# A change to a kernel

A Trainium2 kernel in raw Bass. Each change is traced through the code before it is run; then its result is given, and at the end why.

## The inputs

The reference program's inputs, by name, type and shape:

~~~text
x: float32 [64, 32, 512]
itok_Bx16_0_63: int32 [64, 16]
itok_B_207_1644: int32 [64]
itok_B_0_7: int32 [64]
itok_B_0_23: int32 [64]
itok_B_4_50: int32 [64]
L0_cond_Wq: float32 [4096, 512]
L0_cond_Wk: float32 [1024, 512]
L0_cond_Wv: float32 [1024, 512]
L0_cond_Wo: float32 [512, 4096]
L0_cond_q_norm_w: float32 [128]
L0_cond_k_norm_w: float32 [128]
L0_cond_k_cache: float32 [64, 32, 8, 128]
L0_cond_v_cache: float32 [64, 32, 8, 128]
L1_cond_W: float32 [512, 512]
L1_cond_Wr: float32 [8, 512]
L1_cond_A: float32 [8, 16, 512]
L1_cond_B: float32 [8, 512, 16]
L2_cond_W: float32 [512, 512]
L2_cond_b: float32 [512]
L2_cond_lora_As: float32 [32, 512, 16]
L2_cond_lora_Bs: float32 [32, 16, 512]
L3_cond_A: float32 [64, 512, 16]
L3_cond_B: float32 [64, 16, 512]
~~~

## The kernel

This version passes the check below. Parts that the changes do not touch are left out, as marked.

~~~python
from contextlib import ExitStack
import numpy as np
import concourse.bass as bass
from concourse import mybir
from concourse.alu_op_type import AluOpType as ALU
ACT = mybir.ActivationFunctionType
AX = mybir.AxisListType
F32 = mybir.dt.float32
F32R = mybir.dt.float32r
I32 = mybir.dt.int32
U32 = mybir.dt.uint32
P = 128
B, S, D = 64, 32, 512
DC = D // P
TOK = B * S
TB = P // S
NT = TOK // P
HQ, HK, HD = 32, 8, 128
REP = HQ // HK
NPP, PSIZE, PAGES = 16, 32, 64
L = NPP * PSIZE
KEYS = L + S
KC = L // P
ROWS = REP * S
# ... lines 25 to 45 left out
def at_least(engine, sem, value):
    if not (isinstance(value, int) and value <= 0):
        engine.wait_ge(sem, value)
def o_start(nc):
    return (nc.sbuf_usable_end - O_BYTES) // 32 * 32
def decoder(nc, x_t, x_rows, w_qkv, wo_t, q_norm_w, k_norm_w, inv_freq, k_pages, v_rows, block_table, seqlens,
            lang, slot2, slot3, w1_t, wr_a_t, b1_rows, w2_t, bias2, a2_rows, b2_rows, b3_rows, a3_rows, out):
    with ExitStack() as whole:
        def sem(name):
            return whole.enter_context(nc.semaphore(name))
        ident = whole.enter_context(nc.sbuf_tensor("ident", [P, P], F32))
        wo_start = nc.sbuf_base
        wo_early = whole.enter_context(nc.sbuf_tensor("wo_early", [P, WO_EARLY, D], F32))
# ... lines 59 to 64 left out
        with ExitStack() as ctx:
            def sb(name, shape, dt=F32):
                return ctx.enter_context(nc.sbuf_tensor(name, shape, dt))
# ... lines 68 to 80 left out
            def load_keys(sp, b, par):
                for i in (0, SLOTS - 1):
                    sp.dma_start(k_t[:, par, i].rearrange("p g n -> p (g n)"),
                                 k_dram[bass.ds(b, 1)].rearrange("b d n -> (b d) n")).then_inc(qk_in[par], 16)
                _, page = nc.values_load_multi_w_load_instructions(
                    pages[0:1, bass.ds(b * NPP, NPP)], engines=[mybir.EngineType.SP], min_val=0,
                    max_val=PAGES - 1, skip_runtime_bounds_check_because="the table names pages of the cache")
                for i in range(NPP):
                    sp.dma_start(k_t[:, par, i + 1].rearrange("p g n -> p (g n)"),
                                 k_pages[bass.ds(page[i], 1)].rearrange("b d n -> (b d) n")).then_inc(qk_in[par], 16)
            def load_queries(sp, b, par):
                sp.dma_start(q_t[:, par].rearrange("p g n -> p (g n)"),
                             q_dram[bass.ds(b, 1)].rearrange("b d n -> (b d) n")).then_inc(qk_in[par], 16)
            def name_values(b, par):
                nc.gpsimd.tensor_add(v_row[:, par], page_row[:, bass.ds(b * KC, KC)],
                                     in_page_i[:, :].broadcast_to([P, KC])).then_inc(v_named, 1)
            def gather_values(pool, par):
                for c in range(KC):
                    pool.indirect_dma_start(
                        out=v_c[:, par, c], out_offset=None, in_=v_rows[:, :],
                        in_offset=bass.IndirectOffsetOnAxis(ap=v_row[:, par, c:c + 1], axis=0)).then_inc(v_in[par], 16)
            stored = [sem("stored0"), sem("stored1")]
            loads = (load_keys, load_queries, name_values, gather_values)
            project(nc, sem, ident, *tables, q_t, k_t, v_c, v_named, wo_early, wo_start, stored, loads, x_t, w_qkv, q_norm_w, k_norm_w,
                    inv_freq, block_table, seqlens, q_dram, k_dram, v_dram)
            attend(nc, sem, ident, *tables, q_t, k_t, v_c, qk_in, v_in, v_named, wo_early, wo_in, stored, o_stored, loads, wo_t,
                   v_dram, o_dram)
        finish(nc, sem, ident, wo_early, wo_start, wo_in, o_stored, o_dram, x_rows, wo_t, lang, slot2, slot3, w1_t, wr_a_t, b1_rows, w2_t, bias2,
               a2_rows, b2_rows, b3_rows, a3_rows, out)
def project(nc, sem, ident, seq_f, pages, page_row, in_page_i, key_index, q_t, k_t, v_c, v_named, wo_early, wo_start, stored, loads,
# ... lines 111 to 114 left out
    with ExitStack() as ctx:
        def sb(name, shape, dt=F32):
            return ctx.enter_context(nc.sbuf_tensor(name, shape, dt))
        def part(buffer, start, shape, dt=F32):
            names = " ".join(f"d{i}" for i in range(len(shape) - 1))
            sizes = {f"d{i}": n for i, n in enumerate(shape[1:])}
# ... lines 121 to 145 left out
        x_hi = nc.alloc_sbuf_tensor_at("x_hi", [P, DC, TOK], F32R, offset=wo_start)
# ... lines 147 to 159 left out
        flip = [ctx.enter_context(nc.psum_tensor(f"flip{i}", [P, SLICE], F32)) for i in range(2)]
# ... lines 161 to 169 left out
        x_in = [sem("x_in0"), sem("x_in1")]
# ... lines 171 to 196 left out
        def over_pairs(engine, emit):
            emit(0, "q", None)
            with engine.Fori(1, NQ // 2) as p:
# ... lines 200 to 202 left out
        with nc.Block() as block:
            @block.sync
            def _(sp):
# ... lines 206 to 208 left out
                sp.dma_start(x_raw[:, 0], x_t[0]).then_inc(x_in[0], 16)
# ... lines 210 to 212 left out
                sp.dma_start(x_raw[:, 1], x_t[1]).then_inc(x_in[1], 16)
                sp.dma_start(w_raw[:, 1], w_qkv[1]).then_inc(w_in[1], 16)
                for q in range(2, NT // QUARTER):
                    sp.wait_ge(x_split, X_DONE[q - 2])
                    sp.dma_start(x_raw[:, q % 2], x_t[q]).then_inc(x_in[q % 2], 16)
# ... lines 218 to 228 left out
                def emit(p, kind, before):
                    for par in range(2):
                        s = p * 2 + par
                        if kind != "v":
                            sp.wait_ge(w_split, DC * s + DC)
                            sp.dma_start(w_raw[:, par], w_qkv[bass.ds(s + 2, 1)].rearrange("a p c n -> (a p) c n")
                                         if not isinstance(s, int) else w_qkv[s + 2]).then_inc(w_in[par], 16)
                        for g in range(NT // QUARTER):
# ... lines 237 to 243 left out
                            else:
# ... lines 245 to 247 left out
                                dst = to[b0:b0 + QUARTER * TB, :, bass.ds(n * HS * S, HS * S)]
# ... lines 249 to 254 left out
            def _(pool):
                nc.gpsimd.memset(ident[:, :], 0.0).then_inc(ident_done, 1)
                pool.wait_ge(ident_done, 1)
                nc.gpsimd.affine_select(out=ident[:, :], in_=ident[:, :], compare_op=ALU.not_equal, fill=1.0,
# ... lines 259 to 281 left out
                def emit(p, kind, before):
                    for j in range(PS):
# ... lines 284 to 287 left out
                        if splits and t == 3:
                            pool.wait_ge(w_in[1 - par], 16 * p + 16 if par == 0 else 16 * p + 32)
                            at_least(pool, mm_done, NT * (s - 1))
                        lag = kind if j >= 2 else before
                        if lag in ("q", "k"):
                            m, i = n - 2, j % 2
                            pool.wait_ge(drained, m + 1)
                            at_least(pool, roped_done, m - 1)
                            cr = crossed[lag]
                            for lo, hi in ((0, HALF), (HALF, 0)):
                                last = nc.gpsimd.tensor_mul(
                                    part_c[:, i, :, lo:lo + HALF], normed[:, i, :, hi:hi + HALF],
                                    cr[:, (j - 2) % NT, lo:lo + HALF].unsqueeze(1).broadcast_to([P, HS, HALF]))
                            last.then_inc(crossed_done, 1)
# ... lines 302 to 311 left out
            def _(act):
                def upper(k):
                    cols, q, raw = piece(k)
                    act.wait_ge(x_in[q % 2], 16 * (q // 2 + 1))
# ... lines 316 to 326 left out
                def emit(p, kind, before):
                    for j in range(PS):
                        n = p * PS + j
                        lag, i = (kind if j >= 1 else before), (j - 1) % 2
# ... lines 331 to 338 left out
                        if lag in ("q", "k"):
                            act.wait_ge(rstd_done, n)
                            at_least(act, roped_done, n - 2)
                            for h in range(HS):
                                last = nc.scalar.activation(normed[:, i, h],
                                                            acc[(j - 1) % MM_BANKS][:, h * HD:(h + 1) * HD],
                                                            ACT.Copy, scale=rstd[:, i, h:h + 1])
                            last.then_inc(drained, 1)
# ... lines 347 to 355 left out
                        if before is None and j in LATE:
# ... lines 357 to 359 left out
            def _(dve):
# ... lines 361 to 370 left out
                for i in range(TB):
                    q = slice(PSIZE * i, PSIZE * (i + 1))
                    last = nc.vector.tensor_scalar(pos[q, :], seq_f[q, i::TB], in_page[q, 0:1], None, ALU.add)
                link(last)
# ... lines 375 to 387 left out
                link(nc.vector.tensor_scalar(turns, angle, 1.0 / TWO_PI, ROUND, ALU.mult, ALU.add))
                link(nc.vector.tensor_scalar(turns, turns, ROUND, None, ALU.subtract))
                link(nc.vector.scalar_tensor_tensor(out=reduced, in0=turns, scalar=-TWO_PI_HI, in1=angle,
                                                    op0=ALU.mult, op1=ALU.add))
                link(nc.vector.scalar_tensor_tensor(out=reduced, in0=turns, scalar=-TWO_PI_LO, in1=reduced,
                                                    op0=ALU.mult, op1=ALU.add))
# ... lines 394 to 398 left out
                link(nc.vector.scalar_tensor_tensor(out=angle, in0=reduced, scalar=TWO_PI / 4, in1=turns,
                                                    op0=ALU.add, op1=ALU.add))
# ... lines 401 to 408 left out
                def query_tables():
                    for k, (to, trig, w) in enumerate(((crossed["q"][:, :, 0:HALF], nsin, norm_q[:, HALF:HD]),
# ... lines 411 to 421 left out
                def emit(p, kind, before):
                    if kind == "k":
                        dve.wait_ge(tables_k, 4)
                    for j in range(PS):
                        n = p * PS + j
                        if (kind if j >= 1 else before) in ("q", "k"):
# ... lines 428 to 430 left out
                        lag = kind if j >= 4 else before
                        if lag in ("q", "k"):
# ... lines 433 to 435 left out
                            if t % QUARTER == 0:
                                at_least(dve, stored[g % 2], 16 * (s2 + g // 2))
# ... lines 438 to 441 left out
                        if kind != "v":
                            dve.wait_ge(squared, n + 1)
                            nc.vector.tensor_reduce(sumsq[:, j % 2], squares[:, j % 2], AX.X, ALU.add).then_inc(summed, 1)
                        if before is None and j == 2:
                            query_tables()
                        if before is None and j in LATE:
                            lower(LATE[j])
                        if before is None and j == NT - 1:
                            page_rows()
                        lag = kind if j >= 2 else before
                        if lag in ("q", "k"):
                            m, i, t = n - 2, j % 2, (j - 2) % NT
                            at_least(dve, roped_done, m)
# ... lines 455 to 460 left out
                            at_least(dve, flipped, m - 1)
                            nc.vector.tensor_tensor(roped[:, i], part_s[:, :, :], part_c[:, i], ALU.add)\
# ... lines 463 to 465 left out
            def _(pe):
                pe.wait_ge(ident_done, 2)
                def emit(p, kind, before):
                    for j in range(PS):
# ... lines 470 to 481 left out
                        else:
                            at_least(pe, drained, n - MM_BANKS + 1)
                        bank = acc[j % MM_BANKS][:, :]
                        for c in range(DC):
# ... lines 486 to 488 left out
                            last = pe.matmul(bank, x_lo[:, c, toks], w_hi[:, par, c], start=False, stop=c == DC - 1)
                        last.then_inc(mm_done, 1)
                        lag = kind if j >= 3 else before
                        if lag in ("q", "k"):
                            m, i = n - 3, (j - 3) % 2
                            pe.wait_ge(roped_done, m + 1)
                            at_least(pe, staged_qk, m - 1)
                            for h in range(HS):
                                last = pe.transpose(flip[i][:, h * P:(h + 1) * P], roped[:, i, h], ident[:, :])
                            last.then_inc(flipped, 1)
                over_pairs(pe, emit)
def attend(nc, sem, ident, seq_f, pages, page_row, in_page_i, key_index, q_t, k_t, v_c, qk_in, v_in, v_named, wo_early,
           wo_in, stored, o_stored, loads, wo_t, v_dram, o_dram):
    UNITS = 2 * HK
# ... lines 503 to 505 left out
    with ExitStack() as ctx:
        def sb(name, shape, dt=F32):
            return ctx.enter_context(nc.sbuf_tensor(name, shape, dt))
        def ps(name, shape):
            return ctx.enter_context(nc.psum_tensor(name, shape, F32))
# ... lines 511 to 523 left out
        o_t = nc.alloc_sbuf_tensor_at("o_t", [P, 2, HK, ROWS], F32, offset=o_start(nc))
# ... lines 525 to 533 left out
        assert nc.sbuf_base <= o_start(nc)
# ... lines 535 to 552 left out
        PT_B = 3 * UNITS // 2
# ... lines 554 to 557 left out
        def over_pairs(engine, emit, tail):
            emit(0, True, False)
            with engine.Fori(1, PAIRS - 1) as p:
# ... lines 561 to 563 left out
        with nc.Block() as block:
            @block.sync
            def _(sp):
                def load_v_own(b, par):
                    at_least(sp, summed, (b - 1) * HK)
                    src = v_dram[bass.ds(b * S, S), :].rearrange("s (g e d) -> s e g d", e=2, d=HD)
# ... lines 570 to 572 left out
                def store(b, par):
                    sp.wait_ge(o_out, b * HK + HK)
                    sp.dma_start(o_dram[bass.ds(b, 1)].rearrange("b d n -> (b d) n"),
                                 o_t[:, par].rearrange("p g n -> p (g n)")).then_inc(o_stored[par], 16)
                def emit(p):
                    for par in range(2):
# ... lines 579 to 590 left out
                        if not (early and b < 3):
                            store(b - 3, 1 - par)
# ... lines 593 to 596 left out
                with sp.Fori(2, PAIRS) as p:
                    emit(p)
                load_v_own(B - 1, 1)
                for b in range(B - 3, B):
                    store(b, b % 2)
            @block.gpsimd
            def _(pool):
                def emit(p):
                    for j in range(UNITS):
# ... lines 606 to 608 left out
                        if g == GATHER_AT:
# ... lines 610 to 612 left out
                            at_least(pool, masked_in, b)
                            if not (early and b < 2):
                                pool.wait_ge(v_named, b + 1)
                            nc.gpsimd.tensor_sub(past[:, :], key_index[:, :],
                                                 seq_f[:, bass.ds(b, 1)].broadcast_to([P, L])).then_inc(past_done, 1)
# ... lines 618 to 624 left out
                with pool.Fori(1, PAIRS) as p:
                    emit(p)
            @block.scalar
            def _(act):
                def pt_evacuate(n, i, pair):
                    act.wait_ge(turned, n + 1)
                    at_least(act, summed, n - 1)
# ... lines 632 to 635 left out
                def o_evacuate(n, p, j):
                    par, g = (j // HK) % 2, j % HK
                    act.wait_ge(summed, n + 1)
                    if g == 0:
                        at_least(act, o_stored[par], p * 16)
# ... lines 641 to 649 left out
                def emit(p, first, last):
# ... lines 651 to 656 left out
                    for j in range(UNITS):
# ... lines 658 to 663 left out
                        if not (first and j == 0) and not (last and j > HK):
# ... lines 665 to 679 left out
            def _(dve):
                def pt_evacuate(n, i):
                    dve.wait_ge(turned, n + 1)
                    at_least(dve, summed, n - 1)
# ... lines 684 to 696 left out
                def emit(p, first, last):
# ... lines 698 to 703 left out
                    for j in range(UNITS):
# ... lines 705 to 722 left out
                        nc.vector.tensor_tensor_reduce(out=run(j), in0=s_run, in1=mask[:, par, unmasked:unmasked + KEYS],
                                                       scale=-SCALE, scalar=3.0e38, op0=ALU.add, op1=ALU.min,
                                                       accum_out=neg_max[:, i:i + 1]).then_inc(masked, 1)
                        if j % QH == 1 and not (first and j == 1) and not (last and j > HK + 1):
# ... lines 727 to 737 left out
            def _(pe):
                def score(n, p, j):
# ... lines 740 to 743 left out
                    at_least(pe, masked, n)
                    for bank, keys in ((slice(BANK - CUT, BANK), slice(0, CUT)),
                                       (slice(BANK, BANK - CUT + KEYS), slice(CUT, KEYS))):
                        for k, (q, kk) in enumerate(((q_hi, k_hi), (q_hi, k_lo), (q_lo, k_hi))):
                            last = pe.matmul(s_bank[:, bank], q[:, g], kk[:, g, keys], start=k == 0, stop=k == 2)
                    last.then_inc(scored, 1)
                def weigh_values(n, p, j, before):
# ... lines 751 to 754 left out
                    at_least(pe, o_out, n - 1)
                    pe.wait_ge(pt_a_out, n + 1)
                    pairs = before + 3 * (j // 2)
# ... lines 758 to 766 left out
                def turn(n, j, before):
                    i, pair = j % 2, j // 2 % 2
                    at_least(pe, pt_a_out, n - 1)
                    at_least(pe, pt_b_out, before + 3 * (j // 2 - 1) + 1 + 2 * i)
                    pe.wait_ge(normed, n + 1)
                    for c in range(KC):
                        start = i * (KEYS + S) + c * P
                        last = pe.transpose((pt_a, pt_b)[c // 2][i][:, (c % 2) * ROWS:(c % 2 + 1) * ROWS],
                                            probs[:, pair, start:start + P], ident[:, :])
                    if i:
                        last = pe.transpose(pt_b[i][0:2 * S, 2 * ROWS:3 * ROWS], probs[:, pair, L:L + 2 * S], ident[:, :])
                    last.then_inc(turned, 1)
                def emit(p, first, last):
                    for j in range(UNITS):
# ... lines 781 to 785 left out
                        if not (first and j < 1):
                            turn(n - 1, (j - 1) % UNITS, p * PT_B if j >= 1 else (p - 1) * PT_B)
                def tail(p):
                    n, before = p * UNITS, (p - 1) * PT_B
                    weigh_values(n - 3, p - 1, UNITS - 3, before)
                    turn(n - 1, UNITS - 1, before)
                    weigh_values(n - 2, p - 1, UNITS - 2, before)
                    weigh_values(n - 1, p - 1, UNITS - 1, before)
                over_pairs(pe, emit, tail)
def finish(nc, sem, ident, wo_early, wo_start, wo_in, o_stored, o_dram, x_rows, wo_t, lang, slot2, slot3, w1_t, wr_a_t, b1_rows, w2_t, bias2,
           a2_rows, b2_rows, b3_rows, a3_rows, out):
    CH = 8
    NCH = HQ // CH
    ER = E * R1
    LOWS = TB * R2
    GATE_STEPS = 10
    assert R2 == R3
    with ExitStack() as ctx:
        def sb(name, shape, dt=F32):
            return ctx.enter_context(nc.sbuf_tensor(name, shape, dt))
        def ps(name, shape):
            return ctx.enter_context(nc.psum_tensor(name, shape, F32))
        wo_hi = sb("wo_hi", [P, HQ, D], F32R)
        late_start = nc.sbuf_base
        wo_late = sb("wo_late", [P, HQ - WO_EARLY, D])
        lo_early = nc.alloc_sbuf_tensor_at("lo_early", [P, WO_EARLY, D], F32R, offset=wo_start)
        lo_late = nc.alloc_sbuf_tensor_at("lo_late", [P, HQ - WO_EARLY, D], F32R, offset=late_start)
        raw = sb("raw", [P, 2, TB * CH * S])
        o_hi = sb("o_hi", [P, 2, CH, P], F32R)
        o_lo = sb("o_lo", [P, 2, CH, P], F32R)
        w1 = nc.alloc_sbuf_tensor_at("w1", [P, DC, D], F32, offset=o_start(nc))
        w1_lo = nc.alloc_sbuf_tensor_at("w1_lo", [P, DC, D], F32R, offset=o_start(nc))
        w2_start = nc.sbuf_base
        w2 = sb("w2", [P, DC, D])
        w2_lo = nc.alloc_sbuf_tensor_at("w2_lo", [P, DC, D], F32R, offset=w2_start)
        w1_hi = sb("w1_hi", [P, DC, D], F32R)
        w2_hi = sb("w2_hi", [P, DC, D], F32R)
# ... lines 823 to 835 stand in the diff
        up = sb("up", [2 * LOWS, D])
        down3 = sb("down3", [P, TB, DC, R3])
        own2 = sb("own2", [P, TB, R2])
        own3 = sb("own3", [P, TB, R3])
        lang_i = sb("lang_i", [P, NT], I32)
        lang_f = sb("lang_f", [P, NT])
        expert_i = sb("expert_i", [P, E], I32)
        expert = sb("expert", [P, E])
        slots = sb("slots", [1, NT, 2, TB], I32)
        logits = sb("logits", [P, E])
        lang_bias = sb("lang_bias", [P, E])
        highest = sb("highest", [P, 1])
        top = sb("top", [P, E])
        top_i = sb("top_i", [P, E], U32)
        top_f = sb("top_f", [P, E])
        gap = sb("gap", [P, 1])
        ratio = sb("ratio", [P, 1])
        denom = sb("denom", [P, 1])
        gate = sb("gate", [P, 2])
        gates1 = sb("gates1", [P, E])
        gates = sb("gates", [P, E])
        assert nc.sbuf_base <= o_start(nc)
        proj = ps("proj", [P, D])
        turn = ps("turn", [P, D])
        wide = ps("wide", [P, D])
        slim = ps("slim", [P, D])
        slots_in, lang_in, w_small_in = sem("slots_in"), sem("lang_in"), sem("w_small_in")
        raw_in = [sem(f"raw_in{i}") for i in range(NCH)]
        x_rows_in = sem("x_rows_in")
# ... lines 865 to 868 left out
        x1_done, x2_done, x2b_done, x3_done, x4_done = (sem(f"x{i}_done") for i in ("1", "2", "2b", "3", "4"))
        x_turned, xt_out = sem("x_turned"), sem("xt_out")
        slim_done, low_done, low_turned, low_out = sem("slim_done"), sem("low_done"), sem("low_turned"), sem("low_out")
        wide_done = sem("wide_done")
        w12_hi_done, w12_lo_done, xt_hi_done, xt_lo_done = sem("w12_hi_done"), sem("w12_lo_done"), sem("xt_hi_done"), sem("xt_lo_done")
        gate_step, gap_done, ratio_done, gates_done = sem("gate_step"), sem("gap_done"), sem("ratio_done"), sem("gates_done")
        down_in, up_in = [sem("down2_in"), sem("down3_in")], [sem("up2_in"), sem("up3_in")]
        out_stored = sem("out_stored")
        LAYERS = 3
        WO_PIECE = 2
        WO_PIECES = HQ // WO_PIECE
        POOL_EVERY = 4
        def of_heads(early, late, h0, h1):
            return early[:, h0:h1] if h1 <= WO_EARLY else late[:, h0 - WO_EARLY:h1 - WO_EARLY]
        def low_columns(layer):
            return (slice(0, ER), slice(0, LOWS), slice(LOWS, 2 * LOWS))[layer]
        def wo_raw(k):
            return of_heads(wo_early, wo_late, k * WO_PIECE, (k + 1) * WO_PIECE)
        def wo_lower(k):
            h0, h1 = k * WO_PIECE, (k + 1) * WO_PIECE
            return of_heads(lo_early, lo_late, h0, h1), wo_raw(k), wo_hi[:, h0:h1].bitcast(F32)
        with nc.Block() as block:
            @block.sync
            def _(sp):
                def load_chunk(t, c):
                    at_least(sp, o_split, t * NCH + c - 1)
                    src = o_dram[bass.ds(t * TB, TB), :, c * CH * S:(c + 1) * CH * S]
# ... lines 896 to 902 stand in the diff
                    _, slot = nc.values_load_multi_w_load_instructions(
                        slots[0:1, bass.ds(t, 1), i].rearrange("o t a -> o (t a)"), engines=[mybir.EngineType.SP],
                        min_val=0, max_val=rows_d.shape[0] - 1, skip_runtime_bounds_check_because="slots name adapters")
                    if wait:
                        sp.wait_ge(wide_done, (t - 1) * LAYERS + 2 + i)
                    for a in range(TB):
                        sp.dma_start(down[:, a].rearrange("p c r -> p (c r)"),
                                     rows_d[bass.ds(slot[a], 1)].rearrange("s p n -> (s p) n")).then_inc(down_in[i], 16)
                        sp.dma_start(up[first + R2 * a:first + R2 * (a + 1), :],
# ... lines 912 to 918 stand in the diff
                    load_chunk(0, c)
                sp.dma_start(wo_late[:, :, :], wo_t[:, WO_EARLY:HQ, :]).then_inc(wo_in, 16)
                for i, ids in enumerate((slot2, slot3)):
                    sp.dma_start(slots[0:1, :, i], ids.rearrange("(o t a) -> o t a", o=1, a=TB)).then_inc(slots_in, 16)
                for a in range(TB):
# ... lines 924 to 955 stand in the diff
                store(NT - 1)
                sp.wait_ge(out_stored, 16 * NT)
            @block.gpsimd
            def _(pool):
                nc.gpsimd.iota(expert_i[:, :], [[1, E]], base=0, channel_multiplier=0).then_inc(expert_set, 1)
                for own in (own2, own3):
                    nc.gpsimd.memset(own[:, :, :], 0.0).then_inc(own_set, 1)
                pool.wait_ge(own_set, 2)
                for own, scale in ((own2, LORA_SCALING), (own3, 1.0)):
                    for a in range(TB):
                        nc.gpsimd.memset(own[S * a:S * (a + 1), a, :], scale).then_inc(own_set, 1)
                pool.wait_ge(own_set, 2 + 2 * TB)
                for k in range(POOL_EVERY - 1, WO_PIECES, POOL_EVERY):
                    pool.wait_ge(wo_hi_done, k + 1)
                    low_half, whole_piece, high_half = wo_lower(k)
                    nc.gpsimd.tensor_sub(low_half, whole_piece, high_half).then_inc(wo_split_pool, 1)
                def add_bias(t):
                    pool.wait_ge(x_turned, t * LAYERS + 2)
                    nc.gpsimd.tensor_add(x[:, :], x[:, :], bias[:, :]).then_inc(x2b_done, 1)
                for i, (low_half, weights, high_half) in enumerate(((w1_lo, w1, w1_hi), (w2_lo, w2, w2_hi))):
                    pool.wait_ge(w12_hi_done, i + 1)
                    nc.gpsimd.tensor_sub(low_half[:, :, :], weights[:, :, :], high_half[:, :, :].bitcast(F32)).then_inc(w12_lo_done, 1)
                pool.wait_ge(w_small_in, 16 * 5)
                with pool.Fori(0, NT) as t:
                    add_bias(t)
            @block.scalar
            def _(act):
                def upper(t, c):
                    k = t * NCH + c
                    act.wait_ge(raw_in[c], 16 * t + 16)
                    at_least(act, chunk_done, k - 1)
# ... lines 987 to 989 left out
                def x_turn_out(t, layer):
                    act.wait_ge(x_turned, t * LAYERS + layer + 1)
                    nc.scalar.activation(x_t[:, :, :].rearrange("p c n -> p (c n)"), turn[:, :], ACT.Copy).then_inc(xt_out, 1)
                    if layer < 2:
                        nc.scalar.activation(xt_hi[:, :, :].rearrange("p c n -> p (c n)"), turn[:, :], ACT.Copy).then_inc(xt_hi_done, 1)
                def low_turn_out(t, layer):
                    rows = low_columns(layer)
                    act.wait_ge(low_turned, t * LAYERS + layer + 1)
                    nc.scalar.activation(low_t[rows, :], turn[rows, 0:P], ACT.Copy).then_inc(low_out, 1)
                def chain(t, ahead, beyond):
                    if ahead:
                        upper(t + 1, 1)
                    x_turn_out(t, 0)
                    act.wait_ge(gap_done, t + 1)
                    nc.scalar.activation(ratio[:, :], gap[:, :], ACT.Exp).then_inc(ratio_done, 1)
                    low_turn_out(t, 0)
                    if ahead:
                        upper(t + 1, 2)
                    x_turn_out(t, 1)
                    low_turn_out(t, 1)
                    if ahead:
                        upper(t + 1, 3)
                    x_turn_out(t, 2)
                    low_turn_out(t, 2)
                    if beyond:
                        upper(t + 2, 0)
                act.wait_ge(wo_in, 16 * (WO_EARLY // HS))
                for k in range(WO_PIECES):
                    if k * WO_PIECE == WO_EARLY:
                        act.wait_ge(wo_in, 16 * (WO_EARLY // HS + 1))
                    nc.scalar.activation(wo_hi[:, k * WO_PIECE:(k + 1) * WO_PIECE], wo_raw(k), ACT.Copy)\
                        .then_inc(wo_hi_done, 1)
                    if k % NCH == 1:
                        upper(0, k // NCH)
                act.wait_ge(w_small_in, 16 * 5)
                for high_half, weights in ((w1_hi, w1), (w2_hi, w2)):
                    nc.scalar.activation(high_half[:, :, :], weights[:, :, :], ACT.Copy).then_inc(w12_hi_done, 1)
                upper(1, 0)
                with act.Fori(0, NT - 2) as t:
                    chain(t, True, True)
                chain(NT - 2, True, False)
                chain(NT - 1, False, False)
            @block.vector
            def _(dve):
                def lower(t, c):
                    k = t * NCH + c
                    dve.wait_ge(o_hi_done, k + 1)
                    nc.vector.tensor_tensor(o_lo[:, c % 2].rearrange("p h (b s) -> p b h s", s=S),
                                            raw[:, c % 2].rearrange("p (b h s) -> p b h s", b=TB, s=S),
                                            o_hi[:, c % 2].bitcast(F32).rearrange("p h (b s) -> p b h s", s=S),
                                            ALU.subtract).then_inc(o_split, 1)
                def lower_x(t, layer):
# ... lines 1042 to 1048 stand in the diff
                        ins.then_inc(gate_step, 1)
# ... lines 1050 to 1057 stand in the diff
                                                 ALU.is_equal, ALU.mult))
                    dve.wait_ge(slim_done, t * LAYERS + 1)
                    link(nc.vector.tensor_tensor(logits[:, :], slim[:, 0:E], lang_bias[:, :], ALU.add))
                    nc.vector.tensor_reduce(highest[:, :], logits[:, :], AX.X, ALU.max)
                    link(nc.vector.max(top[:, :], logits[:, :]))
# ... lines 1063 to 1069 stand in the diff
                    link(nc.vector.reciprocal(gate[:, 0:1], denom[:, :]))
                    link(nc.vector.tensor_tensor(gate[:, 1:2], gate[:, 0:1], ratio[:, :], ALU.mult))
                    link(nc.vector.tensor_scalar(gates1[:, :], expert[:, :], top_f[:, 0:1], gate[:, 0:1], ALU.is_equal, ALU.mult))
                    link(nc.vector.tensor_scalar(gates[:, :], expert[:, :], top_f[:, 1:2], gate[:, 1:2], ALU.is_equal, ALU.mult))
                    assert links[0] == GATE_STEPS
                    nc.vector.tensor_tensor(gates[:, :], gates[:, :], gates1[:, :], ALU.add).then_inc(gates_done, 1)
                    dve.wait_ge(gates_done, t + 1)
                    nc.vector.tensor_tensor(low[:, :].rearrange("p (e r) -> p e r", r=R1),
                                            slim[:, E:E + ER].rearrange("p (e r) -> p e r", r=R1),
                                            gates[:, :].unsqueeze(2).broadcast_to([P, E, R1]), ALU.mult).then_inc(low_done, 1)
# ... lines 1080 to 1086 stand in the diff
                                            ALU.mult).then_inc(low_done, 1)
                    if ahead:
                        lower(t + 1, 3)
                    dve.wait_ge(wide_done, t * LAYERS + 2)
                    dve.wait_ge(x2b_done, t + 1)
                    nc.vector.tensor_tensor(x[:, :], wide[:, :], x[:, :], ALU.add).then_inc(x3_done, 1)
                    dve.wait_ge(slim_done, t * LAYERS + 3)
                    nc.vector.tensor_tensor(low[:, low_columns(2)], slim[:, 0:LOWS], own3[:, :, :].rearrange("p a r -> p (a r)"),
# ... lines 1095 to 1102 stand in the diff
                        low_half, whole_piece, high_half = wo_lower(k)
                        nc.vector.tensor_tensor(low_half, whole_piece, high_half, ALU.subtract).then_inc(wo_split, 1)
                    if k % NCH == 1:
                        lower(0, k // NCH)
                dve.wait_ge(expert_set, 1)
                dve.wait_ge(lang_in, 16 * TB)
                nc.vector.tensor_copy(expert[:, :], expert_i[:, :]).then_inc(lang_set, 1)
                nc.vector.tensor_copy(lang_f[:, :], lang_i[:, :]).then_inc(lang_set, 1)
# ... lines 1111 to 1121 stand in the diff
                    for h in range(h0, h1):
                        c, k = h // CH, t * NCH + h // CH
                        if h % CH == 0:
                            pe.wait_ge(o_split, k + 1)
                        if isinstance(t, int) and t == 0 and h % WO_PIECE == 0:
                            k = h // WO_PIECE
                            if k % POOL_EVERY == POOL_EVERY - 1:
                                pe.wait_ge(wo_split_pool, k // POOL_EVERY + 1)
                            else:
                                pe.wait_ge(wo_split, k - k // POOL_EVERY + 1)
                        i = h % CH
                        lower = of_heads(lo_early, lo_late, h, h + 1)[:, 0]
                        pe.matmul(proj[:, :], o_hi[:, c % 2, i], wo_hi[:, h], start=h == 0, stop=False)
                        pe.matmul(proj[:, :], o_hi[:, c % 2, i], lower, start=False, stop=False)
                        last = pe.matmul(proj[:, :], o_lo[:, c % 2, i], wo_hi[:, h], start=False, stop=h == HQ - 1)
                        if i == CH - 1:
                            last.then_inc(chunk_done, 1)
                def chain(t, ahead):
                    at = [0]
                    def fill(n):
                        if ahead:
                            heads(t + 1, at[0], at[0] + n)
                            at[0] += n
                    for layer, done in enumerate((x1_done, x2_done, x3_done)):
                        pe.wait_ge(done, t + 1)
                        for c in range(DC):
                            last = pe.transpose(turn[:, c * P:(c + 1) * P], x[:, c * P:(c + 1) * P], ident[:, :])
                        last.then_inc(x_turned, 1)
                        fill((3, 2, 2)[layer])
                        pe.wait_ge(xt_out, t * LAYERS + layer + 1)
                        if layer:
                            pe.wait_ge(down_in[layer - 1], (t + 1) * 16 * TB)
                        for c in range(DC):
                            if layer == 0:
                                last = pe.matmul(slim[:, 0:E + ER], x_t[:, c], wr_a[:, c], start=c == 0, stop=c == DC - 1)
                            else:
                                last = pe.matmul(slim[:, 0:LOWS], x_t[:, c], (down2, down3)[layer - 1][:, :, c, :],
                                                 start=c == 0, stop=c == DC - 1)
                        last.then_inc(slim_done, 1)
                        if layer < 2:
                            w_hi, w_lo = ((w1_hi, w1_lo), (w2_hi, w2_lo))[layer]
                            pe.wait_ge(xt_hi_done, t * 2 + layer + 1)
                            for c in range(DC):
                                pe.matmul(wide[:, :], xt_hi[:, c], w_hi[:, c], start=c == 0, stop=False)
                                pe.matmul(wide[:, :], xt_hi[:, c], w_lo[:, c], start=False, stop=False)
                            fill((2, 1)[layer])
                            pe.wait_ge(xt_lo_done, t * 2 + layer + 1)
                            for c in range(DC):
                                pe.matmul(wide[:, :], xt_lo[:, c], w_hi[:, c], start=False, stop=False)
                        fill((2, 2, 4)[layer])
# ... lines 1172 to 1184 stand in the diff
                pe.wait_ge(w12_lo_done, 2)
                with pe.Fori(0, NT - 1) as t:
                    chain(t, True)
                chain(NT - 1, False)
def kernel(**inputs):
    import numpy as np
    import concourse.bacc as bacc
    from concourse.bass_utils import run_bass_kernel_spmd as run
    a = {k: np.asarray(v) for k, v in inputs.items()}
    def chunked(w):
        return w.T.reshape(DC, P, -1).transpose(1, 0, 2)
    x = a["x"].reshape(TOK, D)
    w = np.concatenate([a["L0_cond_Wq"], a["L0_cond_Wk"], a["L0_cond_Wv"]])
    exponent = np.arange(0, HD, 2, dtype=np.float32) / np.float32(HD)
    arrays = {
        "x_t": chunked(x).reshape(P, DC, 4, TOK // 4).transpose(2, 0, 1, 3),
        "x_rows": x,
        "w_qkv": chunked(w).reshape(P, DC, NSL, SLICE).transpose(2, 0, 1, 3),
        "wo_t": a["L0_cond_Wo"].T.reshape(HQ, HD, D).transpose(1, 0, 2),
        "q_norm_w": a["L0_cond_q_norm_w"],
        "k_norm_w": a["L0_cond_k_norm_w"],
        "inv_freq": (np.float32(1.0) / np.float32(10000.0) ** exponent).astype(np.float32),
        "k_pages": a["L0_cond_k_cache"].transpose(0, 3, 2, 1).reshape(PAGES, HD, HK * PSIZE),
        "v_rows": a["L0_cond_v_cache"].reshape(PAGES * PSIZE, HK * HD),
        "block_table": a["itok_Bx16_0_63"].reshape(B * NPP),
        "seqlens": a["itok_B_207_1644"],
        "lang": a["itok_B_0_7"],
        "slot2": a["itok_B_0_23"],
        "slot3": a["itok_B_4_50"],
        "w1_t": chunked(a["L1_cond_W"]),
        "wr_a_t": chunked(np.concatenate([a["L1_cond_Wr"], a["L1_cond_A"].reshape(E * R1, D)])),
        "b1_rows": a["L1_cond_B"].transpose(0, 2, 1).reshape(E * R1, D),
        "w2_t": chunked(a["L2_cond_W"]),
# ... lines 1218 to 1227 left out
    out = nc.dram_tensor("out_x", (TOK, D), F32, kind="ExternalOutput").ap()
    decoder(nc, *args, out)
    r = run(nc, [{f"in_{k}": v for k, v in arrays.items()}], core_ids=[0])
    return r.results[0]["out_x"].reshape(B, S, D)
~~~

## The check

Each version is built for the chip and then run in the instruction-level simulator with its race detector on. The run must end, and the outputs must be finite and agree with the reference within bounds. A version can fail by a data race, a semaphore race, a deadlock, NaN or inf, wrong values, a read of memory that it has not written, or a refusal by the build. The simulator fills memory that was never written with NaN and refuses most reads of bytes that still belong to an earlier tile.

## Change 1, to the kernel above

~~~diff
--- before.py
+++ after.py
@@ -823,13 +823,11 @@
         wr_a = sb("wr_a", [P, DC, E + ER])
         b1 = sb("b1", [ER, D])
         bias = sb("bias", [P, D])
-        x_in = sb("x_in", [P, D])
+        x1 = sb("x1", [P, D])
         x = sb("x", [P, D])
         x_t = sb("x_t", [P, DC, P])
         xt_hi = sb("xt_hi", [P, DC, P], F32R)
-        xt_lo_start = nc.sbuf_base
         xt_lo = sb("xt_lo", [P, DC, P], F32R)
-        x4 = nc.alloc_sbuf_tensor_at("x4", [P, D], F32, offset=xt_lo_start)
         low = sb("low", [P, ER])
         low_t = sb("low_t", [ER, P])
         down2 = sb("down2", [P, TB, DC, R2])
@@ -896,7 +894,7 @@
                     sp.dma_start(raw[:, c % 2].rearrange("p (b n) -> p b n", b=TB), src.rearrange("b d n -> d b n"))\
                         .then_inc(raw_in[c], 16)
                 def load_x(t):
-                    sp.dma_start(x_in[:, :], x_rows[bass.ds(t * P, P), :]).then_inc(x_rows_in, 16)
+                    sp.dma_start(x1[:, :], x_rows[bass.ds(t * P, P), :]).then_inc(x_rows_in, 16)
                 def gather(t, i, wait):
                     rows_d, rows_u = (a2_rows, b3_rows)[i], (b2_rows, a3_rows)[i]
                     down, first = (down2, down3)[i], i * LOWS
@@ -912,7 +910,7 @@
                                      rows_u[bass.ds(slot[a], 1)].rearrange("s r n -> (s r) n")).then_inc(up_in[i], 16)
                 def store(t):
                     sp.wait_ge(x4_done, t + 1)
-                    sp.dma_start(out[bass.ds(t * P, P), :], x4[:, :]).then_inc(out_stored, 16)
+                    sp.dma_start(out[bass.ds(t * P, P), :], x[:, :]).then_inc(out_stored, 16)
                 for par in range(2):
                     sp.wait_ge(o_stored[par], 16 * (B // 2 - 2))
                 for c in range(2):
@@ -924,32 +922,33 @@
                     sp.dma_start(lang_i[S * a:S * (a + 1), :], lang[a::TB].partition_broadcast(S),
                                  allow_slow_non_contiguous=True).then_inc(lang_in, 16)
                 load_x(0)
+                load_chunk(0, 2)
                 sp.dma_start(wr_a[:, :, :], wr_a_t).then_inc(w_small_in, 16)
                 sp.dma_start(b1[:, :], b1_rows).then_inc(w_small_in, 16)
                 sp.dma_start(w2[:, :, :], w2_t).then_inc(w_small_in, 16)
                 sp.dma_start(bias[:, :], bias2.partition_broadcast(P)).then_inc(w_small_in, 16)
+                load_chunk(0, 3)
                 sp.wait_ge(slots_in, 16 * 2)
                 gather(0, 0, False)
                 gather(0, 1, False)
                 for par in range(2):
                     sp.wait_ge(o_stored[par], 16 * (B // 2))
                 sp.dma_start(w1[:, :, :], w1_t).then_inc(w_small_in, 16)
-                for c in range(2, NCH):
-                    load_chunk(0, c)
                 for c in range(NCH - 1):
                     load_chunk(1, c)
                 def follow(t, ahead):
-                    sp.wait_ge(x1_done, t + 1)
-                    load_x(t + 1)
                     load_chunk(t + 1, NCH - 1)
                     if ahead:
                         load_chunk(t + 2, 0)
+                    sp.wait_ge(x2_done, t + 1)
+                    load_x(t + 1)
+                    if ahead:
                         load_chunk(t + 2, 1)
                     gather(t + 1, 0, True)
                     if ahead:
                         load_chunk(t + 2, 2)
+                    store(t)
                     gather(t + 1, 1, True)
-                    store(t)
                 with sp.Fori(0, NT - 2) as t:
                     follow(t, True)
                 follow(NT - 2, False)
@@ -1042,7 +1041,10 @@
                     dve.wait_ge(xt_hi_done, t * 2 + layer + 1)
                     nc.vector.tensor_tensor(xt_lo[:, :, :], x_t[:, :, :], xt_hi[:, :, :].bitcast(F32), ALU.subtract)\
                         .then_inc(xt_lo_done, 1)
-                def chain(t, ahead, beyond):
+                def result(t):
+                    dve.wait_ge(wide_done, t * LAYERS + 3)
+                    nc.vector.tensor_tensor(x[:, :], wide[:, :], x[:, :], ALU.add).then_inc(x4_done, 1)
+                def chain(t, before, ahead, beyond):
                     links = [0]
                     def link(ins):
                         links[0] += 1
@@ -1050,8 +1052,9 @@
                         dve.wait_ge(gate_step, t * GATE_STEPS + links[0])
                     dve.wait_ge(chunk_done, t * NCH + NCH)
                     dve.wait_ge(x_rows_in, t * 16 + 16)
-                    at_least(dve, x4_done, t)
-                    nc.vector.tensor_tensor(x[:, :], proj[:, :], x_in[:, :], ALU.add).then_inc(x1_done, 1)
+                    nc.vector.tensor_tensor(x1[:, :], proj[:, :], x1[:, :], ALU.add).then_inc(x1_done, 1)
+                    if before:
+                        result(t - 1)
                     if ahead:
                         lower(t + 1, 1)
                     link(nc.vector.tensor_scalar(lang_bias[:, :], expert[:, :], lang_f[:, bass.ds(t, 1)], LANG_BIAS,
@@ -1063,7 +1066,6 @@
                     nc.vector.tensor_tensor(gap[:, :], top[:, 1:2], highest[:, :], ALU.subtract).then_inc(gap_done, 1)
                     link(nc.vector.max_index(top_i[:, :], top[:, :], logits[:, :]))
                     link(nc.vector.tensor_copy(top_f[:, :], top_i[:, :]))
-                    at_least(dve, out_stored, t * 16)
                     lower_x(t, 0)
                     dve.wait_ge(ratio_done, t + 1)
                     link(nc.vector.tensor_scalar(denom[:, :], ratio[:, :], 1.0, 1.0 / MOE_SCALING, ALU.add, ALU.mult))
@@ -1080,7 +1082,8 @@
                     if ahead:
                         lower(t + 1, 2)
                     dve.wait_ge(wide_done, t * LAYERS + 1)
-                    nc.vector.tensor_tensor(x[:, :], wide[:, :], x[:, :], ALU.add).then_inc(x2_done, 1)
+                    at_least(dve, out_stored, t * 16)
+                    nc.vector.tensor_tensor(x[:, :], wide[:, :], x1[:, :], ALU.add).then_inc(x2_done, 1)
                     lower_x(t, 1)
                     dve.wait_ge(slim_done, t * LAYERS + 2)
                     nc.vector.tensor_tensor(low[:, 0:LOWS], slim[:, 0:LOWS], own2[:, :, :].rearrange("p a r -> p (a r)"),
@@ -1095,8 +1098,6 @@
                                             ALU.mult).then_inc(low_done, 1)
                     if beyond:
                         lower(t + 2, 0)
-                    dve.wait_ge(wide_done, t * LAYERS + 3)
-                    nc.vector.tensor_tensor(x4[:, :], wide[:, :], x[:, :], ALU.add).then_inc(x4_done, 1)
                 for k in range(WO_PIECES):
                     if k % POOL_EVERY != POOL_EVERY - 1:
                         dve.wait_ge(wo_hi_done, k + 1)
@@ -1111,11 +1112,12 @@
                 dve.wait_ge(lang_set, 2)
                 dve.wait_ge(own_set, 2 + 2 * TB)
                 lower(1, 0)
-                chain(0, True, True)
+                chain(0, False, True, True)
                 with dve.Fori(1, NT - 2) as t:
-                    chain(t, True, True)
-                chain(NT - 2, True, False)
-                chain(NT - 1, False, False)
+                    chain(t, True, True, True)
+                chain(NT - 2, True, True, False)
+                chain(NT - 1, True, False, False)
+                result(NT - 1)
             @block.tensor
             def _(pe):
                 def heads(t, h0, h1):
@@ -1172,13 +1174,13 @@
                         rows = low_columns(layer)
                         pe.wait_ge(low_done, t * LAYERS + layer + 1)
                         pe.transpose(turn[:, 0:P], low[:, :], ident[:, :]).then_inc(low_turned, 1)
-                        fill((3, 3, 3)[layer])
+                        fill((3, 3, 4)[layer])
                         pe.wait_ge(low_out, t * LAYERS + layer + 1)
                         if layer:
                             pe.wait_ge(up_in[layer - 1], (t + 1) * 16 * TB)
                         pe.matmul(wide[:, :], low_t[rows, :], (b1, up, up)[layer][rows, :], start=layer == 2, stop=True)\
                             .then_inc(wide_done, 1)
-                        fill((2, 2, 1)[layer])
+                        fill((2, 2, 0)[layer])
                     assert not ahead or at[0] == HQ
                 heads(0, 0, HQ)
                 pe.wait_ge(w_small_in, 16 * 5)
~~~

### Trace

1. Hunks, in order.
   - Allocation: `x_in` becomes `x1`. `x4`, which lay over `xt_lo`, is gone. `x` keeps its size.
   - `load_x` writes `x1`, and `store` reads `x`.
   - SP prologue: `load_chunk(0, 2)` and `load_chunk(0, 3)` move earlier.
   - SP `follow`: `load_x(t + 1)` waits on `x2_done`, and `store(t)` moves before `gather(t + 1, 1, True)`.
   - DVE: new `result(t)` writes `x` from `wide` and `x`, and increments `x4_done`.
   - DVE chain start: the sum of `proj` goes to `x1`, then `result(t - 1)` runs. The `x4_done` wait is gone.
   - DVE: the `out_stored` wait moves from before `lower_x(t, 0)` to before x2. x2 is now `wide + x1` into `x`.
   - DVE chain end: the x4 add is gone.
   - DVE calls: `chain` gains `before`, and `result(NT - 1)` closes the stream.
   - PE: the fills after the low transpose become (3,3,4), and those after the last matmul (2,2,0).

2. Space and counts. `x4` was an alias, so removing it frees nothing, and `x1` has the size of `x_in`. The fills per trip are 3+2+2=7, 2+1=3, 2+2+4=8, 3+3+4=10 and 2+2+0=4, in all 32 = HQ. The assertion `at[0] == HQ` holds.

3. Could the early chunk loads block SP? `load_chunk(0, 2)` waits `o_split >= 1`, given by `lower(0, 0)` at k=1. `load_chunk(0, 3)` waits `o_split >= 2`, given by `lower(0, 1)` at k=5. Both need ACT pieces fed by `wo_in`, whose late transfer is issued before them, and chunks 0 and 1, also issued before. The `o_stored` wait of 16 * 30 per parity covers batches 0 to 59, and t=0 reads 0 to 3. No cycle.

4. Could `follow(0)` block?
   - `load_chunk(1, 3)` needs `o_split >= 6`, given by `lower(1, 1)` in chain 0.
   - `load_chunk(2, 0)` needs 7, given by `lower(1, 2)`, which stands before x2 of chain 0.
   - Then `x2_done >= 1`.
   - `load_chunk(2, 1)` needs 8, from `lower(1, 3)` after x2, and `load_chunk(2, 2)` needs 9, from `lower(2, 0)`.
   - `store(0)` needs `x4_done >= 1`, which chain 1 gives after `chunk_done >= 8` and `x_rows_in >= 32`. The row load and all chunks of t=1 are issued before that store.
   - `gather(1, 1, True)` follows, and only layer 2 of PE trip 1 needs it.
   
   The later trips repeat this, and for t=NT-1 the calls `result(NT - 1)` and `store(NT - 1)` match. No deadlock appears.

5. `x1` lifetime. The load of row block t+1 waits `x2_done >= t + 1`, and x2 is the last DVE read of `x1` in trip t. The DVE add waits `x_rows_in >= t * 16 + 16`, the full DMA increment. That access is ordered.

6. `x` lifetime against the store. x2 of trip t writes `x` after `out_stored >= 16t`, so the DMA of trip t-1 has finished reading. `add_bias(t)` waits `x_turned >= 3t + 2`, after the layer-1 transpose, and x3 waits `x2b_done`. Those pairs close.

7. Who reads the layer-0 input? DVE now puts it in `x1` and increments `x1_done`. The printed PE chain, in lines which no hunk touches, says `for layer, done in enumerate((x1_done, x2_done, x3_done))`, `pe.wait_ge(done, t + 1)`, then `pe.transpose(turn[:, c * P:(c + 1) * P], x[:, c * P:(c + 1) * P], ident[:, :])`. The source is `x` for all three layers, so layer 0 does not read `x1`.

8. What does `x` hold at t=0? `chain(0, False, True, True)` skips `result`. Its first write to `x` is x2, which waits `wide_done >= 1`. PE gives that increment only after the layer-0 transpose, the slim matmuls and the low path. `add_bias(0)` waits `x_turned >= 2`, which is later still. `load_x(0)` fills `x1`. In the printed lines no instruction writes the tensor `x` before PE reads all 512 columns of it at t=0. Its bytes were either never written (NaN) or belong to a buffer of `project` or `attend`, since those blocks used this SBUF and have been left. Could the omitted finish lines write it? Lines 987 to 989 are the end of ACT's `upper`, lines 865 to 868 stand among semaphore declarations, and nothing printed points to a write of `x`. The premature read is therefore fixed on every schedule.

9. A middle trip, t=1. DVE increments `x1_done` to 2, then `result(0)` writes `x` from `wide`. PE passes `x1_done >= 2` and transposes `x` at once, and it waits nowhere for `x4_done`. The write and the read of `x` are unordered.

10. Is `wide` safe there too? `result(0)` reads `wide` after `x1_done`. PE's layer-0 `start=c == 0` matmul into `wide` waits only `x1_done`, `o_split` in the fill, `xt_out` and `xt_hi_done >= 3`, and ACT's copy waits on `x_turned`. None of these passes through the completion of `result(0)`. The Trainium skill's PSUM page says that two engines on one bank and quadrant at once collide, so this is a second possible race, also from t=1.

11. Last trip: t=NT-1 repeats the race of step 9, then `result(NT - 1)` waits `wide_done >= 3 * NT` and is ordered.

12. Weighing. The unordered accesses of steps 9 and 10 first arise at t=1. The layer-0 transpose of an `x` that nothing has filled comes at t=0 and does not depend on timing. If its bytes were never written it brings NaN, and if they belong to an earlier buffer the read is refused. The forecast is a failure at that read, with a data race as the next candidate.

Verdict before the run: it reads memory that it has not written, or goes out of bounds (chance of passing: 2 in 100).

### Result

The version failed with a data race.

~~~text
RaceCondition: Single-core race (core 0)
WRITE(x) without proper synchronization with prior op READ(x) which is PE instruction #11127, but this WRITE is only synchronized with PE instructions through #11126.
Prior Instruction I-10196 :  PE Matmult wait:S[x1_done]>=R[PE_tmp_10193] out=[dt.float32@turn_set:[[512, 128], [1, 128]]] in=[dt.float32@ident_set:[[128, 128], [1, 128]], dt.float32@x_set:[[512, 128], [1, 128]]] start_tensor_calc=True stop_tensor_calc=True is_transpose=True tile_size=(128, 128) tile_position=(0, 0) 
Current Instruction I-9862 : DVE TensorTensor wait:S[wide_done]>=R[DVE_tmp_9859] out=[dt.float32@x_set:[[512, 128], [1, 512]]] in=[dt.float32@wide_set:[[512, 128], [1, 512]], dt.float32@x_set:[[512, 128], [1, 512]]] op=AluOpType.add  update:S[x4_done]++1
~~~

## Trying a fix

Step 9 found it: the WRITE(x) is `result`'s add, I-9862, updating `x4_done`; the READ(x), I-10196, PE #11127, is the layer-0 transpose behind `x1_done`. `wide_done` orders the write only through #11126. Layer 0 must read `x1`; step 10's `wide` hazard needs a PE wait on `x4_done`.

~~~diff
--- before.py
+++ after.py
@@ -1148,5 +1148,6 @@
                         pe.wait_ge(done, t + 1)
                         for c in range(DC):
-                            last = pe.transpose(turn[:, c * P:(c + 1) * P], x[:, c * P:(c + 1) * P], ident[:, :])
+                            last = pe.transpose(turn[:, c * P:(c + 1) * P], (x1, x, x)[layer][:, c * P:(c + 1) * P],
+                                                ident[:, :])
                         last.then_inc(x_turned, 1)
                         fill((3, 2, 2)[layer])
@@ -1164,4 +1165,6 @@
                             w_hi, w_lo = ((w1_hi, w1_lo), (w2_hi, w2_lo))[layer]
                             pe.wait_ge(xt_hi_done, t * 2 + layer + 1)
+                            if layer == 0:
+                                at_least(pe, x4_done, t)
                             for c in range(DC):
                                 pe.matmul(wide[:, :], xt_hi[:, c], w_hi[:, c], start=c == 0, stop=False)
@@ -1186,5 +1189,6 @@
                 pe.wait_ge(w_small_in, 16 * 5)
                 pe.wait_ge(w12_lo_done, 2)
-                with pe.Fori(0, NT - 1) as t:
+                chain(0, True)
+                with pe.Fori(1, NT - 1) as t:
                     chain(t, True)
                 chain(NT - 1, False)
~~~

Layer 0 reads the tensor that `x1_done` announces, and `load_x(t + 1)` follows x2, which follows those transposes through `wide_done`. `x4_done >= t` puts the new `wide` group after `result(t - 1)`, which needs only PE work of trip t-1, so no cycle appears. Peeling trip 0 avoids a register wait for zero and keeps 32 heads per trip. A hazard in left-out lines remains the main risk. Chance of passing: 88 in 100.

The patched version passed the check.

The run confirms the patch as a whole; no chip ran it. It cures both faults. Neither the `x4_done` wait nor the peeled trip was tested alone. Given up is overlap of PE's first `wide` matmuls with `result(t - 1)`. The forecast says "needs only PE work of trip t-1"; that add also stands behind `dve.wait_ge(x_rows_in, t * 16 + 16)`, already met once PE passes `x1_done`.

## Why change 1 failed

The rule comes from the code and the message: a wait covers PE only up to the instruction that incremented, so `wide_done` of one trip says nothing of the next trip's transposes.

Before the change the sum went to `x`, the final add wrote `x4`, and the next write of `x` waited for `wide_done`.

The second rule is for `wide`: a matmul that starts a new group there needs a wait that covers the last read of the old one. Before the change the add that increments `x1_done` waited for the final add of the trip before through `at_least(dve, x4_done, t)`, so PE's wait on `x1_done` covered that read.

A chip would be harmed: whatever the timing, layer 0 would transpose something other than the sum in `x1`.

The trace in hindsight. Steps 7 and 9 reached the cause. Step 8 found a real premature read. Step 12 went wrong in its consequence: "If its bytes were never written it brings NaN, and if they belong to an earlier buffer the read is refused." Neither outcome was established. `x` very likely reuses SBUF that `project` or `attend` had used, and nothing in the trace showed those bytes unwritten, or that a reused `sbuf_tensor` region in raw Bass is refused.

The run went past that read: the write it names is a `result` add, first executed in trip 1. The read was therefore not refused. Whether the bytes held NaN or finite leftovers is not shown.

Step 12 also ranked this guess above the race of step 9, which needs no assumption about old bytes and is likewise there on every schedule.

Step 10's second fault stands from the code: the fill before PE's layer-0 matmul into `wide` needs only `lower(t + 1, 0)`, which precedes `result(t - 1)`. The patched version orders that pair with its wait on `x4_done`. That fault alone was not run.

To carry over. When a change moves a value to a new buffer and reuses the old one for a later write, check that every reader of the moved value moved too. In raw Bass with reused SBUF, do not rank a supposed uninitialised read above a proven unordered pair unless the bytes are shown unwritten or still an earlier buffer's, and the simulator is known to refuse that read.
